# A change to a kernel

A Trainium2 kernel in raw Bass. Each change is traced through the code before it is run; then its result is given, and at the end why.

## The inputs

From the reference program:

~~~python
kernel_name = 'mk_macaron_d1_jaxref_r8_8a7b65'
~~~

The reference program's inputs, by name, type and shape:

~~~text
L0_attn_x: float32 [8, 512, 128]
L0_attn_miu_x: float32 [1, 1, 128]
L0_attn_lambda_: float32 [5, 1, 1, 128]
L0_attn_A_lora: float32 [128, 160]
L0_attn_B_lora: float32 [5, 32, 128]
L0_attn_td_miu: float32 [1, 1, 128]
L0_attn_td_A: float32 [128, 64]
L0_attn_td_B: float32 [64, 128]
L0_attn_u: float32 [2, 64]
L0_attn_Wr: float32 [128, 128]
L0_attn_Wk: float32 [128, 128]
L0_attn_Wv: float32 [128, 128]
L0_attn_Wg: float32 [128, 128]
L0_attn_Wo: float32 [128, 128]
L0_attn_gn_gamma: float32 [128]
L0_attn_gn_beta: float32 [128]
L0_ffn_ln1_w: float32 [128]
L0_ffn_ln1_b: float32 [128]
L0_ffn_w_qkv: float32 [128, 384]
L0_ffn_w_proj: float32 [128, 128]
L0_ffn_ln2_w: float32 [128]
L0_ffn_ln2_b: float32 [128]
L0_ffn_gate_w: float32 [128, 8]
L0_ffn_gate_b: float32 [8]
L0_ffn_w1: float32 [8, 128, 512]
L0_ffn_w2: float32 [8, 512, 128]
~~~

## The kernel

This version passes the check below. Parts that the changes do not touch are left out, as marked.

~~~python
from contextlib import ExitStack
import concourse.bass as bass
from concourse import mybir
F32 = mybir.dt.float32
BF16 = mybir.dt.bfloat16
I32 = mybir.dt.int32
ALU = mybir.AluOpType
ACT = mybir.ActivationFunctionType
AX_X = mybir.AxisListType.X
ds = bass.ds
P = 128
B, T = 8, 512
TOK = B * T
NT = TOK // P
TPB = T // P
H, DK = 16, 8
# ... lines 17 to 19 left out
SPLITS = 2
ROWS = SPLITS * SPLITS * DK
HALF = 64
MAXROW = HALF - SPLITS
# ... lines 24 to 29 left out
RING = 4
# ... lines 31 to 48 left out
def wait_apart(eng, passed, *waits):
    for sem, value in waits:
        eng.wait_ge(sem, value)
# ... lines 52 to 61 left out
def after(eng, sem, j, back=0, per=1):
    if not isinstance(j, int) or j - back >= 0:
        eng.wait_ge(sem, (j - back + 1) * per)
def after_same_parity(eng, sem, j, i, back=0, per=16):
    if not isinstance(j, int) or j - back >= 0:
        eng.wait_ge(sem, (j - back - i) * (per // 2) + per)
class LayerNorm:
    def __init__(self, nc, ctx, name, tiles, eps, width=P, bufs=1):
        self.nc, self.tiles, self.eps, self.width, self.bufs = nc, tiles, eps, width, bufs
# ... lines 71 to 87 left out
    def center(self, vec, n, src, i=0):
        v = self.nc.vector
        v.tensor_reduce(self.total[:], src, AX_X, ALU.add).then_inc(self.mean_step, 1)
        vec.wait_ge(self.mean_step, 2 * n + 1)
        v.tensor_scalar(self.mean[:], self.total[:], 1.0 / self.width, None, ALU.mult).then_inc(self.mean_step, 1)
# ... lines 93 to 99 left out
    def variance(self, vec, n, i=0):
# ... lines 101 to 104 left out
        v.tensor_reduce(self.square_sum[:], self.square[:], AX_X, ALU.add).then_inc(self.sum_step, 1)
        vec.wait_ge(self.sum_step, n + 1)
        v.tensor_scalar(self.var[:, i, :], self.square_sum[:], 1.0 / self.width, self.eps, ALU.mult,
                        ALU.add).then_inc(self.var_ready, 1)
# ... lines 109 to 113 left out
    def scale(self, pool, n, dst, i=0, *waits):
        self.power_(pool, n, i)
        wait_apart(pool, self.passed, (self.pool_step, n + 1), *waits)
        self.nc.gpsimd.tensor_tensor(dst, self.centered[i][:], self.wide(self.rstd[:, i, :]), ALU.mult).then_inc(self.done, 1)
    def scale_on_vector(self, vec, n, dst, i=0):
        vec.wait_ge(self.pool_step, n + 1)
        self.nc.vector.tensor_tensor(dst, self.centered[i][:], self.wide(self.rstd[:, i, :]), ALU.mult).then_inc(self.done, 1)
# ... lines 121 to 128 left out
def load_constants(nc, ctx, d, x_all, padding, xs):
# ... lines 130 to 157 left out
    sb("B_lora", [P, 4, P])
    sb("gn_w_half", [P, 1])
    sb("gn_b_half", [P, 1])
# ... lines 161 to 173 left out
    def load_late(sp, part):
        for dst, src in rest[part::LATE]:
            sp.dma_start(dst[:], src).then_inc(rest_loaded, 16)
        if part < E:
            sp.dma_start(s["w1"][:, part, :], d["L0_ffn_w1"][part]).then_inc(rest_loaded, 16)
            sp.dma_start(s["w2"][:, part, :, :],
                         d["L0_ffn_w2"][part].rearrange("(k c) d -> c k d", c=P)).then_inc(rest_loaded, 16)
        elif part == E:
            sp.dma_start(tiles_of(xs[E * (TOK + P):, :]), padding[:]).then_inc(zeroed, 16)
        elif part <= E + 4:
            f = part - E - 1
            at = slice(f * LORA, (f + 1) * LORA)
            sp.dma_start(s["B_lora"][at, f, :], d[a + "B_lora"][f]).then_inc(rest_loaded, 16)
# ... lines 187 to 189 left out
    with nc.Block() as block:
# ... lines 191 to 205 left out
        def _(pool):
            nc.gpsimd.memset(s["B_lora"][:], 0.0).then_inc(zeros_set, 1)
# ... lines 208 to 210 left out
def qkv_phase(nc, ps, s, x_all, z_all, v_all, qd, kd, load=None):
    with Phase(nc) as ctx:
# ... lines 213 to 230 left out
        v_kept, stored = sem("v_kept"), {k: [sem(k + "_stored0"), sem(k + "_stored1")] for k in "qk"}
        psT, psV = [ps[:, i, :] for i in range(2)], [ps[:, 6 + i, :] for i in range(2)]
        psX = {"q": [ps[:, 2 + i, :] for i in range(2)], "k": [ps[:, 4 + i, :] for i in range(2)]}
        with nc.Block() as block:
# ... lines 235 to 272 left out
            def _(act):
                a = nc.scalar
                def step(j, i, present):
                    o = 1 - i
                    if present(3):
                        for k in "qk":
                            after(act, made[k], j, 3)
                            after_same_parity(act, stored[k][o], j - 3, o, 2)
                            a.activation(parts[k][o][:, 0, :], psX[k][o], ACT.Copy).then_inc(high[k], 1)
# ... lines 282 to 285 left out
                    if present(2):
                        after(act, turned, j, 2)
                        after(act, made["v"], j, 4)
                        a.activation(hT[i][:], psT[i], ACT.Identity, bias=s["ln1_b"][:, 0:1],
                                     scale=s["ln1_w"][:, 0:1]).then_inc(h_ready, 1)
                    if present(3):
# ... lines 292 to 294 left out
                        a.activation(v_all[:, ds((j - 3) * ST, ST), :, 0:DK],
                                     psV[o].rearrange("p (t h d) -> p t h d", h=H, d=DK), ACT.Copy).then_inc(v_kept, 1)
                pipeline(act, SL, 3, step)
            @block.gpsimd
            def _(pool):
                g = nc.gpsimd
                def step(j, i, present):
# ... lines 302 to 304 left out
                    if present(1):
                        free = [] if isinstance(j, int) and j < 3 else [(turned, j - 2)]
# ... lines 307 to 333 left out
def attention_phase(nc, ps, s, v_all, y_all, qd, kd, load=None):
    with Phase(nc) as ctx:
# ... lines 336 to 339 left out
        PAIRS = GROUP // 2
# ... lines 341 to 364 left out
        RINGS, FIRST_RING = 3, 4
# ... lines 366 to 369 left out
        RING = []
# ... lines 371 to 392 left out
        with nc.Block() as block:
            @block.sync
            def _(sp):
# ... lines 396 to 407 left out
                def place(g, i, count):
                    sp.wait_ge(rows_kept, count)
                    for e in range(2):
                        at, rows = HALF * e + MAXROW, SPLITS * PAIRS * TPB
# ... lines 412 to 433 left out
            def _(pool):
# ... lines 435 to 457 left out
                def normalize(b, g, count):
# ... lines 459 to 461 left out
                    g_.tensor_tensor(y_all[:, ds(b * TPB, TPB), g * GROUP * DK:(g + 1) * GROUP * DK].rearrange(
                        "p q (h d) -> p q h d", h=GROUP), o_rows[:, :, :, 0:DK],
                        inv[:].unsqueeze(3).broadcast_to([P, TPB, GROUP, DK]), ALU.mult).then_inc(o_done, 1)
# ... lines 465 to 481 left out
            def _(pe):
# ... lines 483 to 490 left out
                def ring_free(b, g, first, last, *user):
                    G = NG * b + g
                    at = RING.index(user) - RINGS
# ... lines 494 to 540 left out
                def step(b, g, first, last):
# ... lines 542 to 544 left out
                    for u in range(TPB):
# ... lines 546 to 553 left out
                        def values(part):
# ... lines 555 to 560 left out
                            elif not (first and g == 0):
                                pv((g - 1) % NG, TPB - 1, unit - 1, part)
# ... lines 563 to 582 left out
                for part in range(2):
                    pv(NG - 1, TPB - 1, TPB * NG * B - 1, part)
                turn_o(NG * B)
            @block.scalar
            def _(act):
                a = nc.scalar
                def keep_rows(i, count):
                    act.wait_ge(rows_turned, count)
                    if not (isinstance(count, int) and count < 3):
                        act.wait_ge(rows_placed, PLACED * (count - 2))
                    a.activation(max_rows[i][0:NMAX, :], ring("m")[0:NMAX, 0:P], ACT.Copy).then_inc(rows_kept, 1)
                def keep_o(count):
                    act.wait_ge(pv_unit, TPB * count)
                    if not (isinstance(count, int) and count < 2):
                        act.wait_ge(o_turned, count - 1)
                    a.activation(oT[:], psO, ACT.Copy).then_inc(o_kept, 1)
                def copy_o(count):
                    act.wait_ge(o_turned, count)
                    if not (isinstance(count, int) and count == 1):
                        act.wait_ge(o_done, count - 1)
                    a.activation(o_rows[:], ring("o").rearrange("p (q h w) -> p q h w", q=TPB, h=GROUP)[:, :, :, 0:DK + 1],
                                 ACT.Copy).then_inc(o_copied, 1)
                keep_rows(0, 1)
                def step(b, g, first, last):
                    G = NG * b + g
                    for u in range(TPB):
# ... lines 609 to 615 left out
                        for n, h in enumerate(E_ORDER):
# ... lines 617 to 619 left out
                            a.activation(probs[u % 2][:, h, :], ring("e", u, n), ACT.Exp,
                                         scale=float(DK) ** -0.5).then_inc(e_read, 1)
# ... lines 622 to 625 left out
            def _(vec):
# ... lines 627 to 630 left out
                def reduce_pair(i, u, pair, group):
                    vec.wait_ge(s_ready, 8 * group + 2 * u + pair + 1)
                    if u == 0 and pair == 0 and not (isinstance(group, int) and group < 2):
# ... lines 634 to 650 left out
        self.sem, self.n = sem, 0
# ... lines 652 to 655 left out
def project_phase(nc, ps, s, x_all, z_all, rows, expert, first_row, xs):
    with Phase(nc) as ctx:
# ... lines 658 to 672 left out
        total, above, tiles, ends, delta = (sb("total", [P, E]), sb("above", [P, E, NT]), sb("tiles", [P, E]),
                                            sb("ends", [P, E]), sb("delta", [P, E]))
# ... lines 675 to 686 left out
        def tiles_in(j):
            return slice(j * ST, (j + 1) * ST)
        with nc.Block() as block:
# ... lines 690 to 748 left out
            def _(act):
                a = nc.scalar
                a.activation(rows[:, :, P:], s["token"][:].unsqueeze(2), ACT.Copy).then_inc(numbered, 1)
                for k in range(SL + 3):
                    if k < SL:
# ... lines 754 to 756 left out
                        a.activation(yT[k % 2][:], psY[k % 2], ACT.Copy).then_inc(y_kept, 1)
                    if k >= 3:
# ... lines 759 to 762 left out
                        a.activation(h2T[j % 2][:], psH[j % 2], ACT.Identity, bias=s["ln2_b"][:, 0:1],
                                     scale=s["ln2_w"][:, 0:1]).then_inc(h_kept, 1)
            @block.vector
            def _(vec):
# ... lines 767 to 772 left out
                steps.mark(v.tensor_scalar(base[:], c[:, 0:E], float(TOK + P), None, ALU.mult))
                for i in range(2):
                    steps.mark(v.memset(one_hot[i][:, ST:, :], 0.0))
                ready = steps.mark(v.tensor_scalar(edge[:], c[:, 0:NT], float(P), None, ALU.mult))
                vec.wait_ge(vector_step, ready)
                run_set = steps.mark(v.tensor_copy(run[0][:], base[:]))
                def add(j):
# ... lines 780 to 783 left out
                    v.tensor_tensor(x1[j % 3][:], z_all[:, tiles_in(j), :], psP[j % 2].rearrange("p (t c) -> p t c", c=P),
                                    ALU.add).then_inc(x1_ready, 1)
                def halve(j):
                    v.scalar_tensor_tensor(x_all[:, tiles_in(j), :], x1[j % 3][:], 0.5, x_all[:, tiles_in(j), :],
                                           ALU.mult, ALU.add).then_inc(halved, 1)
# ... lines 789 to 800 left out
                def variance(j, done):
# ... lines 802 to 804 left out
                    v.tensor_scalar(var[j % 2][:], moments[j % 2][:, :, 1], EPS, None, ALU.add).then_inc(var_ready, 1)
                def norm(j):
                    vec.wait_ge(rstd_ready, j + 1)
                    vec.wait_ge(y_turned, j + 1)
                    for q in range(ST):
                        last = v.tensor_scalar(rows[:, j * ST + q, 0:P], x1[j % 3][:, q, :], moments[j % 2][:, q, 0:1],
                                               rstd[j % 2][:, q:q + 1],
                                               ALU.subtract, ALU.mult)
                    last.then_inc(normed, 1)
                def logits(j):
                    vec.wait_ge(gated, j + 1)
                    return steps.mark(v.tensor_tensor(logit[:], psL[j % 2].rearrange("p (t e) -> p t e", e=E),
                                                      s["gate_b"][:].unsqueeze(1).broadcast_to([P, ST, E]), ALU.add))
# ... lines 818 to 823 left out
                def numbers(done):
                    vec.wait_ge(vector_step, done)
                    return steps.mark(v.tensor_tensor(equal[:], equal[:], indices, ALU.mult))
# ... lines 827 to 834 left out
                def places(j):
# ... lines 836 to 841 left out
                    added = steps.mark(v.tensor_tensor(place[:], r[:, 0:ST * E].rearrange("p (t e) -> p t e", e=E),
                                                       run[j % 2][:].unsqueeze(1).broadcast_to([P, ST, E]), ALU.add))
                    v.tensor_tensor(run[1 - j % 2][:], run[j % 2][:], r[:, ST * E:], ALU.add).then_inc(ranks_read, 1)
                    return added
                def own_places(j, done):
                    vec.wait_ge(vector_step, done)
                    return steps.mark(v.tensor_tensor(place[:], place[:], one_hot[j % 2][:, 0:ST, :], ALU.mult))
                def slots(j, done):
                    vec.wait_ge(vector_step, done)
                    return steps.mark(v.tensor_reduce(slot_f[:], place[:], AX_X, ALU.add))
# ... lines 852 to 854 left out
                for k in range(1, SL + 5):
                    a, n, l, p = k - 1, k - 2, k - 4, k - 5
                    adds, norms, picks, puts = a < SL, 0 <= n < SL, 0 <= l < SL, 0 <= p
                    if adds:
                        add(a)
# ... lines 860 to 895 left out
                done = steps.mark(v.tensor_reduce(tiles[:], above[:], AX_X, ALU.add))
                vec.wait_ge(vector_step, done)
                steps.mark(v.tensor_scalar(delta[:], tiles[:], -float(P), float(TOK + P), ALU.mult, ALU.add))
                done = steps.mark(v.tensor_tensor_scan(ends[:], s["ones"][:, 0:E], tiles[:], 0.0, ALU.mult, ALU.add))
# ... lines 900 to 903 left out
                done = steps.mark(v.tensor_reduce(crossed[:], over[:], AX_X, ALU.add))
                vec.wait_ge(vector_step, done)
                last = steps.mark(v.tensor_scalar(expert[:], crossed[:], float(E - 1), None, ALU.min))
                done = steps.mark(v.tensor_tensor(over[:], over[:], delta[:].unsqueeze(1).broadcast_to([P, SLOTS, E]), ALU.mult))
                vec.wait_ge(vector_step, done)
                done = steps.mark(v.tensor_reduce(row_f[:], over[:], AX_X, ALU.add))
                vec.wait_ge(vector_step, done)
                done = steps.mark(v.scalar_tensor_tensor(first_row[:], c[:, 0:SLOTS], float(P), row_f[:], ALU.mult, ALU.add))
                vec.wait_ge(vector_step, done)
            @block.gpsimd
            def _(pool):
# ... lines 915 to 921 left out
                def scale(j):
# ... lines 923 to 929 left out
                for k in range(1, SL + 6):
                    if k <= SL:
                        scale(k - 1)
# ... lines 933 to 935 left out
def expert_phase(nc, ps, s, expert, first_row, xs, ys):
    with Phase(nc) as ctx:
# ... lines 938 to 951 left out
        with nc.Block() as block:
# ... lines 953 to 993 left out
            def _(act):
                a = nc.scalar
                def step(j, i, present):
                    i %= 2
                    o = 1 - i
                    if present(0):
                        after(act, x_turned, j, 0)
                        after(act, first_done, j, 2)
                        a.activation(xT[i][:], psX[i][:, 0:P], ACT.Identity, bias=s["ln2_b"][:, 0:1],
                                     scale=s["ln2_w"][:, 0:1]).then_inc(xT_kept, 1)
# ... lines 1004 to 1009 left out
            def _(vec):
                v = nc.vector
                def step(j, slot, present):
# ... lines 1013 to 1018 left out
                    if present(2):
                        after(vec, second_done, j, 2)
                        if not isinstance(j, int) or j >= 2 + RING:
# ... lines 1022 to 1025 left out
            def _(pool):
                def step(j, slot, present):
                    if present(1):
                        tile, at = j - 1, (slot - 1) % RING
                        waits = [(x_loaded[at], (16 // RING) * (tile - at) + 16)]
                        if not isinstance(j, int) or tile >= RING:
                            waits.append((y_stored[at], (16 // RING) * (tile - at)))
                        wait_apart(pool, passed, *waits)
                        nc.gpsimd.tensor_copy(number[at][:], xt[at][:, P:]).then_inc(numbered, 1)
# ... lines 1035 to 1042 left out
def combine_phase(nc, x_all, y_all, ys, out):
    with Phase(nc) as ctx:
        y_loaded = [ctx.semaphore(f"y_loaded{j}") for j in range(SL)]
        added, stored = ctx.semaphore("added"), ctx.semaphore("stored")
        slices = [slice(j * ST, (j + 1) * ST) for j in range(SL)]
        with nc.Block() as block:
# ... lines 1049 to 1053 left out
            def _(vec):
                for j, here in enumerate(slices):
                    vec.wait_ge(y_loaded[j], 16)
                    nc.vector.scalar_tensor_tensor(x_all[:, here, :], y_all[:, here, :], 0.5, x_all[:, here, :],
                                                   ALU.mult, ALU.add).then_inc(added, 1)
# ... lines 1059 to 1070 left out
class Signal:
    def __init__(self, nc, ctx, name, per=1):
        self.sem, self.per = ctx.semaphore(name), per
    def wait(self, eng, b, k=None):
        eng.wait_ge(self.sem, self.per * b + (self.per if k is None else k) + 1)
    def at(self, b, k=None):
        return self.sem, self.per * b + (self.per if k is None else k) + 1
    def free(self, eng, b):
        if not isinstance(b, int) or b > 0:
            self.wait(eng, b, 0)
F_W, F_K, F_V, F_R, F_G = range(5)
LORA = 32
NH, HS = 2, 64
BLOCK = 32
DIAG_LEVELS = 5
LEVELS = 7
GN_EPS = 1e-5 * NH
def turn_phase(nc, ps, s, x_all, y_all, ys, zT):
    with Phase(nc) as ctx:
# ... lines 1090 to 1092 left out
        added, turned, kept, zero = (ctx.semaphore(n) for n in ("added", "r_turned", "r_kept", "r_zero"))
        with nc.Block() as block:
# ... lines 1095 to 1098 left out
            def _(vec):
                def step(j, i, present):
                    o = 1 - i
                    if present(0):
                        x = x_all[:, ds(j * ST, ST), :]
                        after_same_parity(vec, y_loaded[i], j, i)
                        nc.vector.scalar_tensor_tensor(x, y_all[:, ds(j * ST, ST), :], 0.5, x, ALU.mult,
                                                       ALU.add).then_inc(added, 1)
# ... lines 1107 to 1115 left out
            def _(act):
                def step(j, i, present):
# ... lines 1118 to 1120 left out
                    if present(1):
                        after(act, turned, j, 1)
                        nc.scalar.activation(zT[:, ds(j - 1, 1), 1:], ps[:, o:o + 1, :], ACT.Copy).then_inc(kept, 1)
# ... lines 1124 to 1141 left out
def recurrence_phase(nc, ps, s, x_all, zT):
    with Phase(nc) as ctx:
        def sb(name, shape, dt=F32):
            return ctx.enter_context(nc.sbuf_tensor(own(nc, "r_" + name), shape, dt))
        def two(name, shape, dt=F32):
            return [sb(f"{name}{i}", shape, dt) for i in range(2)]
        def signal(name, per=1):
            x = Signal(nc, ctx, "r_" + name, per)
            signals.append(x)
            return x
        signals = []
        passed = {e: ctx.semaphore("r_passed_" + e) for e in ("vec", "pool", "pe")}
        dxa, xm, lora, lora4 = sb("dxa", [P, T]), sb("xm", [P, T]), sb("lora", [P, T]), sb("lora4", [LORA, T])
        shift, mixed = two("shift", [P, T]), [sb(f"mixed{f}", [P, T]) for f in range(5)]
        td_hidden, rate, gate_tanh = sb("td_hidden", [HS, T]), sb("rate", [P, T]), sb("gate_tanh", [P, T])
        q0, k0, ru, v_rows, decay, gate = (two("q0", [P, T]), two("k0", [P, T]), two("ru", [P, T]),
                                           two("v_rows", [P, TPB, P]), two("decay", [P, T]), two("gate", [P, T]))
        qx, kx = two("qx", [P, T]), two("kx", [P, T])
        block_decay = [sb(f"block_decay{l}", [P, T >> l]) for l in range(1, LEVELS + 1)]
        q_factor = [sb(f"q_factor{l}", [P, T >> (l + 1), 2]) for l in range(LEVELS)]
        k_factor = [sb(f"k_factor{l}", [P, T >> (l + 1), 2]) for l in range(LEVELS)]
        diag = sb("diag", [P, NH, TPB, BLOCK])
        aT = sb("aT", [P, NH, TPB, P])
        kT = sb("kT", [P, TPB, P])
        state = [sb(f"state{c}", [P, P]) for c in range(1, TPB)]
        gn = LayerNorm(nc, ctx, "gn", TPB * NH, GN_EPS, HS)
        yn, yg, ygT = sb("yn", [P, TPB, P]), sb("yg", [P, T]), sb("ygT", [P, T])
        dxa_ready, xm_ready, shift_ready = signal("dxa_ready"), signal("xm_ready"), signal("shift_ready", 5)
        lora_made, lora_kept, miu_made, mixed_ready = (
            signal("lora_made"), signal("lora_kept", 2), signal("miu_made", 5), signal("mixed_ready", 5))
        td_made, td_kept, w_made, rate_ready, decay_ready = (
            signal("td_made"), signal("td_kept"), signal("w_made"), signal("rate_ready"), signal("decay_ready"))
        k_made, r_made, v_made, g_made = signal("k_made"), signal("r_made"), signal("v_made"), signal("g_made")
        k_kept, r_kept, ru_kept, v_kept, gt_kept, g_kept = (
            signal("k_kept"), signal("r_kept"), signal("ru_kept"), signal("v_kept"), signal("gt_kept"), signal("g_kept"))
        factors, chain = signal("factors", LEVELS), signal("chain", LEVELS)
        q_next, k_next = signal("q_next", LEVELS), signal("k_next", LEVELS)
# ... lines 1179 to 1185 stand in the diff
        def batches(eng, **parts):
            def run(b, i, *wanted):
                for kind, part in ORDER:
                    here = parts.get(f"{kind}_{part}")
                    if here is not None and kind in wanted:
                        here(*{"scan": (b, i), "mix": (b + 1, 1 - i), "tail": (b - 1, 1 - i), "next": (b + 2, i)}[kind])
            run(-2, 0, "next")
            run(-1, 1, "mix", "next")
            run(0, 0, "scan", "mix", "next")
            with eng.Fori(0, B // 2 - 2) as pair:
                run(2 * pair + 1, 1, "scan", "mix", "tail", "next")
                run(2 * pair + 2, 0, "scan", "mix", "tail", "next")
            run(B - 3, 1, "scan", "mix", "tail", "next")
            run(B - 2, 0, "scan", "mix", "tail")
            run(B - 1, 1, "scan", "tail")
            run(B, 0, "tail")
        started, halved = ctx.semaphore("r_started"), ctx.semaphore("r_halved")
        with nc.Block() as block:
            @block.gpsimd
            def _(pool):
                g = nc.gpsimd
                gn.start(pool)
# ... lines 1208 to 1215 stand in the diff
            @block.vector
            def _(vec):
                nc.vector.tensor_scalar(s["gn_w_half"][:], s["gn_w"][:], 0.5, None, ALU.mult).then_inc(halved, 1)
                nc.vector.tensor_scalar(s["gn_b_half"][:], s["gn_b"][:], 0.5, None, ALU.mult).then_inc(halved, 1)
                vec.wait_ge(halved, 2)
        with nc.Block() as block:
            @block.vector
            def _(vec):
                v = nc.vector
                def next_xm(b, i):
                    x = zT[:, ds(b, 1), 1:].rearrange("p a t -> p (a t)")
                    before = zT[:, ds(b, 1), 0:T].rearrange("p a t -> p (a t)")
                    shift_ready.free(vec, b)
                    v.tensor_tensor(dxa[:], before, x, ALU.subtract).then_inc(dxa_ready.sem, 1)
                    dxa_ready.wait(vec, b)
                    lora_made.free(vec, b)
                    v.scalar_tensor_tensor(xm[:], dxa[:], s["miu_x"][:, 0:1], x, ALU.mult, ALU.add).then_inc(xm_ready.sem, 1)
                def mix_shift(f):
                    def part(b, i):
                        miu_made.wait(vec, b, f + 1)
                        if f >= 2:
                            mixed_ready.wait(vec, b, f - 1)
                        else:
                            mixed_ready.free(vec, b)
                        v.scalar_tensor_tensor(shift[f % 2][:], ps[:, MIU_BANK[f], :], s["lambda"][:, f:f + 1], dxa[:],
                                               ALU.add, ALU.mult).then_inc(shift_ready.sem, 1)
                    return part
                def mix_r(b, i):
                    r_kept.wait(vec, b)
                    if not isinstance(b, int) or b >= 2:
                        level_made.free(vec, b - 1)
                    v.tensor_scalar(ru[i][:], q0[i][:], s["u"][:, 0:1], None, ALU.mult).then_inc(ru_kept.sem, 1)
                def mix_g(b, i):
                    gt_kept.wait(vec, b)
                    if not isinstance(b, int) or b >= 2:
                        ygT_ready.free(vec, b - 1)
                    v.scalar_tensor_tensor(gate[i][:], gate_tanh[:], 1.0, ps[:, G_BANK, :], ALU.add,
                                           ALU.mult).then_inc(g_kept.sem, 1)
                def mix_chain(b, i):
                    decay_ready.wait(vec, b)
                    for l in range(LEVELS):
                        src = decay[i] if l == 0 else block_decay[l - 1]
                        pairs = src[:].rearrange("p (n two) -> p n two", two=2)
                        if l:
                            chain.wait(vec, b, l)
                        else:
                            factors.free(vec, b)
                            state_step.free(vec, b)
                        v.tensor_tensor(block_decay[l][:], pairs[:, :, 0], pairs[:, :, 1], ALU.mult).then_inc(chain.sem, 1)
# ... lines 1265 to 1267 left out
                def next_q(b, i, l):
                    src = q0[i] if l == 0 else qx[l % 2]
                    dst = qx[(l + 1) % 2]
                    factors.wait(vec, b, l + 1)
                    if l == 0:
                        r_kept.wait(vec, b)
                        y_made.free(vec, b)
                        q_next.free(vec, b)
                    else:
                        q_next.wait(vec, b, l)
                        if l <= DIAG_LEVELS:
                            level_made.wait(vec, b, l + 1)
                        else:
                            far_made.wait(vec, b, 1)
                    m = 1 << l
                    v.tensor_tensor(dst[:].rearrange("p (k m) -> p k m", m=m), src[:].rearrange("p (k m) -> p k m", m=m),
                                    q_factor[l][:].rearrange("p n two -> p (n two)").unsqueeze(2).broadcast_to([P, T // m, m]),
                                    ALU.mult).then_inc(q_next.sem, 1)
                def scan_level(l):
                    def part(b, i):
                        keep_level(b, l)
                        next_q(b, i, l)
                    return part
                def scan_far(b, i):
                    next_q(b, i, DIAG_LEVELS + 1)
# ... lines 1293 to 1309 stand in the diff
                def tail_norm(b, i):
                    gn.variance(vec, b)
                def tail_turn(b, i):
                    yn_turned.wait(vec, b)
                    ygT_ready.free(vec, b)
                    v.tensor_scalar(yg[:], ps[:, YT_BANK, :], s["gn_w_half"][:, 0:1], s["gn_b_half"][:, 0:1], ALU.mult,
                                    ALU.add).then_inc(yg_ready.sem, 1)
                    yg_ready.wait(vec, b)
                    out_made.free(vec, b)
                    v.tensor_tensor(ygT[:], yg[:], gate[i][:], ALU.mult).then_inc(ygT_ready.sem, 1)
                def tail_out(b, i):
                    out_made.wait(vec, b)
                    here = x_all[:, ds(b * TPB, TPB), :]
                    v.tensor_tensor(here, here, ps[:, OUT_BANK, :].rearrange("p (t c) -> p t c", c=P),
                                    ALU.add).then_inc(x_added.sem, 1)
                def keep_level(b, l):
                    wait_apart(vec, passed["vec"], level_made.at(b, l + 1), level_kept.at(b, l), near_kept.at(b, 0))
                    v.copy_predicated(diag[:], s["level_masks"][:, l, :].unsqueeze(1).unsqueeze(1).broadcast_to([P, NH, TPB, BLOCK]),
                                      ps[:, LEVEL_BANK:LEVEL_BANK + NH, 0:TPB * BLOCK].rearrange("p h (c w) -> p h c w", c=TPB)
                                      ).then_inc(level_kept.sem, 1)
                batches(vec, next_xm=next_xm, **{f"mix_shift{f}": mix_shift(f) for f in range(5)}, mix_r=mix_r,
                        mix_g=mix_g, mix_chain=mix_chain, scan_start=scan_start, **{f"scan_level{l}": scan_level(l) for l in range(1, DIAG_LEVELS + 1)},
                        scan_far=scan_far, scan_state=scan_state, scan_y=scan_y,
                        tail_norm=tail_norm, tail_turn=tail_turn, tail_out=tail_out)
                x_added.wait(vec, B - 1)
            @block.gpsimd
            def _(pool):
                g = nc.gpsimd
                users = (td_made, k_made, v_made, r_made, g_made)
                def mix_mixed(f):
                    def part(b, i):
                        x = zT[:, ds(b, 1), 1:].rearrange("p a t -> p (a t)")
                        wait_apart(pool, passed["pool"], shift_ready.at(b, f + 1), users[f].at(b, 0))
                        g.tensor_tensor(mixed[f][:], shift[f % 2][:], x, ALU.add).then_inc(mixed_ready.sem, 1)
                    return part
                def next_k(b, i, l):
# ... lines 1346 to 1348 left out
                    if l == 0:
                        k_kept.wait(pool, b)
                        kT_made.free(pool, b)
                    else:
                        k_next.wait(pool, b, l)
                        if l <= DIAG_LEVELS:
                            level_made.wait(pool, b, l + 1)
# ... lines 1356 to 1358 left out
                    g.tensor_tensor(dst[:].rearrange("p (k m) -> p k m", m=m), src[:].rearrange("p (k m) -> p k m", m=m),
                                    k_factor[l][:].rearrange("p n two -> p (n two)").unsqueeze(2).broadcast_to([P, T // m, m]),
                                    ALU.mult).then_inc(k_next.sem, 1)
# ... lines 1362 to 1365 left out
                def tail_norm(b, i):
                    gn.scale(pool, b, yn[:].rearrange("p c (h w) -> p (c h) w", w=HS))
                batches(pool, **{f"mix_mixed{f}": mix_mixed(f) for f in range(5)}, mix_first_k=scan_level(0),
# ... lines 1369 to 1371 left out
            def _(act):
                a = nc.scalar
                def mix_lora(b, i):
                    lora_made.wait(act, b)
                    miu_made.free(act, b)
                    a.activation(lora[:], ps[:, 0, :], ACT.Tanh).then_inc(lora_kept.sem, 1)
                    a.activation(lora4[:], ps[0:LORA, 1, :], ACT.Tanh).then_inc(lora_kept.sem, 1)
                def mix_td(b, i):
                    td_made.wait(act, b)
                    w_made.free(act, b)
                    a.activation(td_hidden[:], ps[0:HS, TD_BANK, :], ACT.Tanh).then_inc(td_kept.sem, 1)
                def mix_rate(b, i):
                    w_made.wait(act, b)
                    decay_ready.free(act, b)
                    a.activation(rate[:], ps[:, W_BANK, :], ACT.Exp, bias=s["td_miu"][:, 0:1]).then_inc(rate_ready.sem, 1)
                    rate_ready.wait(act, b)
                    if not isinstance(b, int) or b >= 2:
                        factors.free(act, b - 1)
                        chain.free(act, b - 1)
                    a.activation(decay[i][:], rate[:], ACT.Exp, scale=-1.0).then_inc(decay_ready.sem, 1)
                def mix_k(b, i):
                    k_made.wait(act, b)
                    if not isinstance(b, int) or b >= 2:
                        level_made.free(act, b - 1)
                        k_next.free(act, b - 1)
                        q_next.free(act, b - 1)
                        y_made.free(act, b - 1)
                    a.activation(k0[i][:], ps[:, K_BANK, :], ACT.Copy).then_inc(k_kept.sem, 1)
                def mix_v(b, i):
                    v_made.wait(act, b)
                    a.activation(v_rows[i][:].rearrange("p c w -> p (c w)"), ps[:, V_BANK, :], ACT.Copy).then_inc(v_kept.sem, 1)
                def mix_r(b, i):
                    r_made.wait(act, b)
                    a.activation(q0[i][:], ps[:, R_BANK, :], ACT.Copy).then_inc(r_kept.sem, 1)
                def mix_g(b, i):
                    g_made.wait(act, b)
                    g_kept.free(act, b)
                    a.activation(gate_tanh[:], ps[:, G_BANK, :], ACT.Tanh, scale=0.5).then_inc(gt_kept.sem, 1)
                def mix_chain(b, i):
                    for l in range(LEVELS):
                        src = decay[i] if l == 0 else block_decay[l - 1]
                        pairs = src[:].rearrange("p (n two) -> p n two", two=2)
                        if l:
                            chain.wait(act, b, l)
                        else:
                            decay_ready.wait(act, b)
                            q_next.free(act, b)
                            k_next.free(act, b)
                        a.activation(q_factor[l][:, :, 1], pairs[:, :, 0], ACT.Copy)
                        a.activation(k_factor[l][:, :, 0], pairs[:, :, 1], ACT.Copy).then_inc(factors.sem, 1)
                def scan_keys(b, i):
                    kT_made.wait(act, b)
                    kv_made.free(act, b)
                    a.activation(kT[:].rearrange("p c w -> p (c w)"), ps[:, KT_BANK, :], ACT.Copy).then_inc(kT_kept.sem, 1)
                    far_made.wait(act, b)
                    y_made.free(act, b)
                    bank = LEVEL_BANK
                    far = ps[:, bank:bank + NH, :].rearrange("p h (c t) -> p h c t", c=TPB)
                    for at, to in ((slice(0, 32), slice(32, 64)), (slice(64, 96), slice(96, 128)), (slice(0, 64), slice(64, 128))):
                        a.activation(aT[at, :, :, to], far[at, :, :, to], ACT.Copy).then_inc(far_kept.sem, 1)
                    level_kept.wait(act, b)
                    for q in range(P // BLOCK):
                        at = slice(q * BLOCK, (q + 1) * BLOCK)
                        a.activation(aT[at, :, :, at], diag[at, :, :, :], ACT.Copy).then_inc(near_kept.sem, 1)
                def scan_y(b, i):
                    gn.squares(act, b)
                batches(act, mix_lora=mix_lora, mix_td=mix_td, mix_rate=mix_rate, mix_k=mix_k, mix_v=mix_v, mix_r=mix_r,
                        mix_g=mix_g, mix_chain=mix_chain, scan_keys=scan_keys, scan_y=scan_y)
            @block.tensor
            def _(pe):
                t = nc.tensor
                def project(b, bank, weights, f, made, rows=P):
                    mixed_ready.wait(pe, b, f + 1)
                    t.matmul(ps[0:rows, bank, :], weights, mixed[f][:], start=True, stop=True).then_inc(made.sem, 1)
                def mix_lora(b, i):
                    xm_ready.wait(pe, b)
                    g_kept.free(pe, b)
                    shift_ready.free(pe, b)
# ... lines 1450 to 1471 stand in the diff
                def mix_rate(b, i):
                    td_kept.wait(pe, b)
                    shift_ready.wait(pe, b, F_V + 1)
                    t.matmul(ps[:, W_BANK, :], s["td_B"][:], td_hidden[:], start=True, stop=True).then_inc(w_made.sem, 1)
                def mix_k(b, i):
                    shift_ready.wait(pe, b, F_R + 1)
                    project(b, K_BANK, s["WkT"][:], F_K, k_made)
                def mix_v(b, i):
                    mixed_ready.wait(pe, b, F_V + 1)
                    for c in range(TPB):
# ... lines 1482 to 1484 left out
                def mix_r(b, i):
                    shift_ready.wait(pe, b, F_G + 1)
                    project(b, R_BANK, s["WrT"][:], F_R, r_made)
                def mix_g(b, i):
                    rate_ready.wait(pe, b)
                    project(b, G_BANK, s["WgT"][:], F_G, g_made)
                def level(b, i, l):
                    if l == 0:
                        needs = [ru_kept.at(b), k_kept.at(b)]
                        q, k = ru[i], k0[i]
                    elif l == 1:
                        needs = [r_kept.at(b), level_kept.at(b, 1)]
                        q, k = q0[i], k0[i]
                    else:
                        needs = [q_next.at(b, l - 1), k_next.at(b, l - 1), level_kept.at(b, l)]
                        q, k = qx[(l - 1) % 2], kx[(l - 1) % 2]
                    wait_apart(pe, passed["pe"], *needs)
                    for c in range(TPB):
                        for block_ in range(P // BLOCK):
                            for h in range(NH):
                                at = slice(h * HS, (h + 1) * HS)
                                tok = slice(c * P + block_ * BLOCK, c * P + (block_ + 1) * BLOCK)
                                last = t.matmul(ps[block_ * BLOCK:(block_ + 1) * BLOCK, LEVEL_BANK + h, c * BLOCK:(c + 1) * BLOCK],
                                                k[at, tok], q[at, tok], start=True, stop=True)
                    last.then_inc(level_made.sem, 1)
# ... lines 1510 to 1513 left out
                def scan_far(b, i):
                    bank = LEVEL_BANK
                    for half in (BLOCK, 2 * BLOCK):
                        l = 5 if half == BLOCK else 6
                        wait_apart(pe, passed["pe"], q_next.at(b, l), k_next.at(b, l), level_kept.at(b))
                        q, k = qx[l % 2], kx[l % 2]
                        for c in range(TPB):
                            for first in range(0, P, 2 * half):
                                for h in range(NH):
                                    at = slice(h * HS, (h + 1) * HS)
                                    last = t.matmul(ps[first:first + half, bank + h, c * P + first + half:c * P + first + 2 * half],
                                                    k[at, c * P + first:c * P + first + half],
                                                    q[at, c * P + first + half:c * P + first + 2 * half],
                                                    start=True, stop=True)
                        last.then_inc(far_made.sem, 1)
                def scan_keys(b, i):
                    k_next.wait(pe, b, LEVELS)
                    x_added.free(pe, b)
                    for c in range(TPB):
                        last = t.transpose(ps[:, KT_BANK, c * P:(c + 1) * P], kx[LEVELS % 2][:, c * P:(c + 1) * P], s["ident"][:])
                    last.then_inc(kT_made.sem, 1)
                def scan_state(b, i):
                    kT_kept.wait(pe, b)
                    v_kept.wait(pe, b)
                    yg_ready.free(pe, b)
                    for c in range(TPB - 1):
                        last = t.matmul(ps[:, KV_BANK, c * P:(c + 1) * P], kT[:, c, :], v_rows[i][:, c, :], start=True, stop=True)
                    last.then_inc(kv_made.sem, 1)
                def scan_y(b, i):
                    far_kept.wait(pe, b)
                    near_kept.wait(pe, b)
                    q_next.wait(pe, b, LEVELS)
# ... lines 1546 to 1556 stand in the diff
                    for c in range(TPB):
                        last = t.transpose(ps[:, YT_BANK, c * P:(c + 1) * P], yn[:, c, :], s["ident"][:])
                    last.then_inc(yn_turned.sem, 1)
                def tail_out(b, i):
                    ygT_ready.wait(pe, b)
                    for c in range(TPB):
# ... lines 1563 to 1569 stand in the diff
                        tail_turn=tail_turn, tail_out=tail_out)
MIU_BANK = (2, 3, 0, 1, 2)
TD_BANK, W_BANK, K_BANK, V_BANK, R_BANK, G_BANK = 3, 0, 1, 3, 2, 0
LEVEL_BANK = 4
KT_BANK, KV_BANK, Y_BANK, YT_BANK, OUT_BANK = 6, 7, 6, 7, 6
ORDER = (("scan", "start"), ("mix", "lora"), ("tail", "norm"), ("scan", "level1"), ("mix", "shift0"),
         ("mix", "mixed0"), ("scan", "level2"), ("mix", "shift1"), ("tail", "turn"), ("mix", "mixed1"),
         ("scan", "level3"), ("mix", "shift2"), ("tail", "out"), ("mix", "td"), ("mix", "mixed2"), ("scan", "level4"),
         ("mix", "shift3"), ("mix", "rate"), ("scan", "level5"), ("mix", "shift4"), ("next", "xm"), ("scan", "far"),
         ("mix", "mixed3"), ("mix", "k"), ("scan", "keys"), ("mix", "mixed4"), ("mix", "v"), ("scan", "state"),
# ... lines 1580 to 1584 left out
        ps = ctx.enter_context(nc.psum_tensor("ps", [P, 8, 512], F32))
# ... lines 1586 to 1647 left out
~~~

## The check

Each version is built for the chip and then run in the instruction-level simulator with its race detector on. The run must end, and the outputs must be finite and agree with the reference within bounds. A version can fail by a data race, a semaphore race, a deadlock, NaN or inf, wrong values, a read of memory that it has not written, or a refusal by the build. The simulator fills memory that was never written with NaN and refuses most reads of bytes that still belong to an earlier tile.

## Change 1, to the kernel above

~~~diff
--- before.py
+++ after.py
@@ -1179,7 +1179,7 @@
         level_made, level_kept = signal("level_made", DIAG_LEVELS + 1), signal("level_kept", DIAG_LEVELS + 1)
         far_made, far_kept, near_kept = signal("far_made", 2), signal("far_kept", 3), signal("near_kept", BLOCK // 8)
         kT_made, kT_kept, kv_made, state_step = (
-            signal("kT_made"), signal("kT_kept"), signal("kv_made"), signal("state_step", 2 * (TPB - 1)))
+            signal("kT_made"), signal("kT_kept"), signal("kv_made"), signal("state_step", TPB - 1))
         y_made, yn_turned, yg_ready, ygT_ready, out_made, x_added = (
             signal("y_made"), signal("yn_turned"), signal("yg_ready"), signal("ygT_ready"), signal("out_made"),
             signal("x_added"))
@@ -1208,8 +1208,7 @@
                 for x in signals:
                     pool.sem_inc(x.sem, 1)
                 n = 0
-                for x, value in ([(diag, 0.0), (aT, 0.0)] + [(x, 0.0) for x in state]
-                                 + [(x, 1.0) for x in q_factor + k_factor]):
+                for x, value in ([(diag, 0.0), (aT, 0.0)] + [(x, 1.0) for x in q_factor + k_factor]):
                     g.memset(x[:], value).then_inc(started, 1)
                     n += 1
                 pool.wait_ge(started, n)
@@ -1293,17 +1292,13 @@
                 def scan_state(b, i):
                     kv_made.wait(vec, b)
                     for c in range(1, TPB):
-                        for h in range(NH):
-                            at = slice(h * HS, (h + 1) * HS)
-                            kv = ps[at, KV_BANK, (c - 1) * P + h * HS:(c - 1) * P + (h + 1) * HS]
-                            n = 2 * (c - 1) + h
-                            if c == 1:
-                                v.tensor_copy(state[0][at, at], kv).then_inc(state_step.sem, 1)
-                            else:
-                                state_step.wait(vec, b, n - 1)
-                                v.scalar_tensor_tensor(state[c - 1][at, at], state[c - 2][at, at],
-                                                       block_decay[LEVELS - 1][at, c - 1:c], kv, ALU.mult,
-                                                       ALU.add).then_inc(state_step.sem, 1)
+                        kv = ps[:, KV_BANK, (c - 1) * P:c * P]
+                        if c == 1:
+                            v.tensor_copy(state[0][:], kv).then_inc(state_step.sem, 1)
+                        else:
+                            state_step.wait(vec, b, c - 1)
+                            v.scalar_tensor_tensor(state[c - 1][:], state[c - 2][:], block_decay[LEVELS - 1][:, c - 1:c], kv,
+                                                   ALU.mult, ALU.add).then_inc(state_step.sem, 1)
                 def scan_y(b, i):
                     y_made.wait(vec, b)
                     gn.center(vec, b, ps[:, Y_BANK, :].rearrange("p (n w) -> p n w", w=HS))
@@ -1450,22 +1445,18 @@
                     t.matmul(ps[:, 0, :], s["A_lora"][:, 0:P], xm[:], start=True, stop=True)
                     k_kept.free(pe, b)
                     t.matmul(ps[0:LORA, 1, :], s["A_lora"][:, P:], xm[:], start=True, stop=True).then_inc(lora_made.sem, 1)
-                def mix_shift(f):
-                    def part(b, i):
-                        if f == 0:
-                            lora_kept.wait(pe, b)
-                            r_kept.free(pe, b)
-                            ru_kept.free(pe, b)
-                        elif f == 1:
-                            v_kept.free(pe, b)
-                        elif f == 4:
-                            shift_ready.wait(pe, b, 1)
-                        if f == 4:
-                            lhsT, rhs = s["B_lora4"][:], lora4[:]
-                        else:
-                            lhsT, rhs = s["B_lora"][:, f, :], lora[:]
-                        t.matmul(ps[:, MIU_BANK[f], :], lhsT, rhs, start=True, stop=True).then_inc(miu_made.sem, 1)
-                    return part
+                def mix_shift0(b, i):
+                    lora_kept.wait(pe, b)
+                    r_kept.free(pe, b)
+                    ru_kept.free(pe, b)
+                    v_kept.free(pe, b)
+                    for f in range(4):
+                        at = slice(f * LORA, (f + 1) * LORA)
+                        t.matmul(ps[:, MIU_BANK[f], :], s["B_lora"][at, f, :], lora[at, :],
+                                 start=True, stop=True).then_inc(miu_made.sem, 1)
+                def mix_shift4(b, i):
+                    shift_ready.wait(pe, b, 1)
+                    t.matmul(ps[:, MIU_BANK[4], :], s["B_lora4"][:], lora4[:], start=True, stop=True).then_inc(miu_made.sem, 1)
                 def mix_td(b, i):
                     shift_ready.wait(pe, b, F_K + 1)
                     project(b, TD_BANK, s["td_A"][:], F_W, td_made, HS)
@@ -1546,11 +1537,14 @@
                     for c in range(TPB):
                         to = c * P
                         if c:
-                            state_step.wait(pe, b, 2 * c)
-                            t.matmul(ps[:, Y_BANK, to:to + P], qx[LEVELS % 2][:, to:to + P], state[c - 1][:], start=True, stop=False)
+                            state_step.wait(pe, b, c)
                         for h in range(NH):
+                            at = slice(h * HS, (h + 1) * HS)
+                            if c:
+                                t.matmul(ps[:, Y_BANK, to + h * HS:to + (h + 1) * HS], qx[LEVELS % 2][at, to:to + P],
+                                         state[c - 1][at, at], start=True, stop=False)
                             last = t.matmul(ps[:, Y_BANK, to + h * HS:to + (h + 1) * HS], aT[:, h, c, :],
-                                            v_rows[i][:, c, h * HS:(h + 1) * HS], start=(c == 0), stop=(c == 0 or h == NH - 1))
+                                            v_rows[i][:, c, h * HS:(h + 1) * HS], start=(c == 0), stop=True)
                     last.then_inc(y_made.sem, 1)
                 def tail_turn(b, i):
                     gn.wait_done(pe, b)
@@ -1563,7 +1557,7 @@
                         last = t.matmul(ps[:, OUT_BANK, c * P:(c + 1) * P], ygT[:, c * P:(c + 1) * P], s["WoT"][:],
                                         start=True, stop=True)
                     last.then_inc(out_made.sem, 1)
-                batches(pe, mix_lora=mix_lora, **{f"mix_shift{f}": mix_shift(f) for f in range(5)}, mix_td=mix_td,
+                batches(pe, mix_lora=mix_lora, mix_shift0=mix_shift0, mix_shift4=mix_shift4, mix_td=mix_td,
                         mix_rate=mix_rate, mix_k=mix_k, mix_v=mix_v, mix_r=mix_r, mix_g=mix_g,
                         scan_start=scan_start, **{f"scan_level{l}": scan_level(l) for l in range(1, DIAG_LEVELS + 1)},
                         scan_far=scan_far, scan_keys=scan_keys, scan_state=scan_state, scan_y=scan_y,
~~~

### Trace

1. Hunks in order.
 - `state_step` goes from `2 * (TPB - 1)` = 6 to `TPB - 1` = 3 counts per batch.
 - The `started` list loses the three `state` memsets.
 - Vector `scan_state` does one full [128,128] operation per `c` instead of two diagonal [64,64] ones, reading KV_BANK 7.
 - Tensor `mix_shift(f)` becomes `mix_shift0` (f = 0..3, 32-row operands, banks 2, 3, 0, 1) and `mix_shift4` (bank 2).
 - Tensor `scan_y` replaces the 128-row state product by a 64-row one per head into Y_BANK 6, with new waits and start/stop flags.
 - The `batches(pe, ...)` call drops the keywords `mix_shift1`, `mix_shift2` and `mix_shift3`.

2. Counts of `state_step`. `pool.sem_inc(x.sem, 1)` seeds the value 1. Each batch adds 3, for c = 1, 2, 3. `wait(vec, b, c - 1)` asks for 3b + c. At b = 0, c = 2 it asks 2, which is the seed plus the copy; c = 3 asks 3. At b = 4, c = 3 it asks 15 = 1 + 12 + 2. The tensor side, `state_step.wait(pe, b, c)`, asks 3b + c + 1: 2, 3, 4 at b = 0 and 22, 23, 24 at b = 7. `state_step.free(vec, b)` in `mix_chain` asks 3b + 1, all steps of b - 1. Every target agrees with its producer.

3. Setup. Does removing the memsets leave unwritten bytes or a stuck wait? `n` is counted in the same loop, so `pool.wait_ge(started, n)` follows the shorter list. `state[0][:]` is wholly written by `tensor_copy`, `state[1][:]` and `state[2][:]` wholly by `scalar_tensor_tensor`, and each is read only after its count. No byte of `state` is read before a write.

4. Operands of `scan_state`. `kv = ps[:, KV_BANK, (c - 1) * P:c * P]` covers columns 0:128, 128:256 and 256:384. The KV matmuls write exactly `c * P:(c + 1) * P` for c = 0..2 on 128 partitions, so all of it was written, and `kv_made` orders it. There is one PSUM tensor input and one SBUF tensor input, with a [P,1] scalar `block_decay[6][:, c-1:c]`; `T >> 7` = 4 columns suffices. The off-diagonal quarters now hold cross-head sums. They are products of finite keys and values carried with a decay of at most one; whether they are ever used is settled in step 6.

5. Reuse of `state`. Batch b + 1 overwrites it after `kv_made.wait(vec, b + 1)`. On tensor those KV matmuls follow `scan_y(b)` in program order, and the Trainium skill's TensorE page states that matmuls start and complete in program order, row tiles included. Hence the reads of batch b are over.

6. Arithmetic of `scan_y`. The new product takes `qx[LEVELS % 2][at, to:to + P]` and `state[c - 1][at, at]`, both starting at partition 0 or 64. It gives 128 tokens by 64 channels for head h. With a zero off-diagonal the old 128-row product gave the same sum. Every read is `[at, at]`, so the cross-head quarters of step 4 are never read.

7. Accumulation bits. Does `start=True` for h = 1 destroy head 0? At c = 1, head 0 starts on columns 128:192, then `aT` adds with start=False and closes. Head 1 then starts on 192:256, clearing the bank's bits but no data, and its `aT` adds. Head 0 gets no further matmul. At c = 3 the columns are 384:448 and 448:512, in the same order. At c = 0 each head is a single start=True write. No two groups are open together.

8. Row tiles in one bank. Heads 0 and 1 use rows 0:64 and 64:128 and both write bank 6 on all quadrants. The Trainium skill's PSUM page warns that different row tiles writing one bank × quadrant at once collide. Issue order at c = 1: rows 0:64, then all 128 rows (`aT`), then rows 64:128, then all 128 rows. At c = 2 rows 0:64 again follow a 128-row matmul. The two half tiles are never neighbours, and the full-array matmul occupies both row groups, so it cannot run beside either half in separate rows. How a full-height matmul orders against a half tile in other tiling modes is not spelled out in the skill; the shared rows are the ground here. This is a residual risk rather than a shown collision.

9. LoRA products. For f = 0..3, `s["B_lora"][at, f, :]` and `lora[at, :]` start at 0, 32, 64, 96, allowed row positions on the skill's TensorE page. The loads fill exactly those `at` rows for index f. The old version multiplied the remaining rows by zero, so the sums agree. The outputs go to banks 2, 3, 0, 1, all distinct, so four adjacent row tiles never share a bank. Each increments `miu_made` in order; with f = 4 that makes 5 per batch.

10. Early writes. Is each bank free by `mix_shift0`?
 - Bank 2: `r_kept.free` covers the last reader of batch b - 1.
 - Bank 3: `v_kept.free` was moved here from f = 1; td's read precedes the V write through the tensor queue's earlier waits and the scalar order.
 - Bank 0: `g_kept.free` was passed in `mix_lora`, and `lora_kept.wait(pe, b)` asks both tanh reads of batch b.
 - Bank 1: `k_kept.free` was passed, and the second tanh read is covered by that same wait.

 Later overwriters keep theirs: td waits for shift 2, rate for shift 3, K for shift 4, R for shift 5. `mix_shift4` waits `shift_ready` 1, so vector has finished f = 0's read of bank 2. `lora4` was ready since `lora_kept`.

11. Could the earlier `v_kept.free` close a cycle? It asks for batch b - 1's V copy, whose matmul is issued in the previous `run` on tensor, and scalar needs only `v_made` there. At b = 0 it is skipped. Vector's waits `miu_made.wait(vec, b, f + 1)` are met sooner. `parts.get` returns None for shift1..3 on tensor and skips them. No cycle appears.

12. Weighing. Counts, initial contents, bank reuse and accumulation all hold. The riskiest new access is the pair of 64-row writes into Y_BANK; the line that closes it is the 128-row `aT[:, h, c, :]` matmul between them. Some doubt remains about how strictly mixed row tiles are judged, and it would show as a bank conflict. The forecast is a pass.

Verdict before the run: it passes the check (chance of passing: 83 in 100).

### Result

The version failed with a data race.

~~~text
PsumBankConflict: PSUM bank conflict (core 0): PE WRITE(ps) and the earlier PE WRITE(ps) both use PSUM bank 6, partitions 0-31, and nothing orders them: the earlier instruction is PE instruction #3106 and engine PE is only synchronized with PE instructions through #3101. PSUM collision: two Tensor Engine matmuls from different row tiles (stationary operands at SBUF partitions 0 and 64, tiling mode 64x128) write the same PSUM bank quadrant (partitions 0-127 and 0-127) without ordering. The PE array runs different row tiles of one tiling mode concurrently; on trn2 this is NRT error 1004 (PSUM_COLLISION) at 4 or more fp32 columns per matmul and silently wrong sums at 1-2 columns.
Prior Instruction I-9344 :  PE Matmult wait:S[r_state_step_7058]>=2 out=[dt.float32@ps_set+3200:[[4096, 128], [1, 64]]] in=[dt.float32@r_state1_7002_set:[[128, 64], [1, 64]], dt.float32@r_qx1_6975_set+128:[[512, 64], [1, 128]]] start_tensor_calc=True stop_tensor_calc=False tile_size=(64, 128) tile_position=(0, 0) 
Current Instruction I-9346 :  PE Matmult out=[dt.float32@ps_set+3264:[[4096, 128], [1, 64]]] in=[dt.float32@r_state1_7002_set+8256:[[128, 64], [1, 64]], dt.float32@r_qx1_6975_set+32896:[[512, 64], [1, 128]]] start_tensor_calc=True stop_tensor_calc=False tile_size=(64, 128) tile_position=(64, 0) 
~~~

## Trying a fix

Step 8 raised this hazard but dismissed it wrongly. Both outputs lie in bank 6: 3200 is 6 * 512 + 128 and 3264 is 64 columns later, so these are the c = 1 products of heads 0 and 1. The prior one, #3106, uses rows 0:64, the current one rows 64:128. PE is synchronized only through #3101. The full-height `aT` matmul between them supplies no completion wait, and c = 2 would switch back from rows 64:128. The split into `state[c - 1][at, at]` products set this off. A repair needs a completion wait at every switch. Taking all c of one head first leaves one switch per batch, which a second `y_made` count can order. The LoRA row tiles use four distinct banks and need no such wait.

~~~diff
--- before.py
+++ after.py
@@ -1182,5 +1182,5 @@
             signal("kT_made"), signal("kT_kept"), signal("kv_made"), signal("state_step", TPB - 1))
         y_made, yn_turned, yg_ready, ygT_ready, out_made, x_added = (
-            signal("y_made"), signal("yn_turned"), signal("yg_ready"), signal("ygT_ready"), signal("out_made"),
+            signal("y_made", NH), signal("yn_turned"), signal("yg_ready"), signal("ygT_ready"), signal("out_made"),
             signal("x_added"))
         def batches(eng, **parts):
@@ -1535,16 +1535,17 @@
                     near_kept.wait(pe, b)
                     q_next.wait(pe, b, LEVELS)
-                    for c in range(TPB):
-                        to = c * P
-                        if c:
-                            state_step.wait(pe, b, c)
-                        for h in range(NH):
-                            at = slice(h * HS, (h + 1) * HS)
+                    for h in range(NH):
+                        at = slice(h * HS, (h + 1) * HS)
+                        if h:
+                            y_made.wait(pe, b, h)
+                        for c in range(TPB):
+                            to = c * P
                             if c:
+                                state_step.wait(pe, b, c)
                                 t.matmul(ps[:, Y_BANK, to + h * HS:to + (h + 1) * HS], qx[LEVELS % 2][at, to:to + P],
                                          state[c - 1][at, at], start=True, stop=False)
                             last = t.matmul(ps[:, Y_BANK, to + h * HS:to + (h + 1) * HS], aT[:, h, c, :],
                                             v_rows[i][:, c, h * HS:(h + 1) * HS], start=(c == 0), stop=True)
-                    last.then_inc(y_made.sem, 1)
+                        last.then_inc(y_made.sem, 1)
                 def tail_turn(b, i):
                     gn.wait_done(pe, b)
~~~

Head 0's last matmul raises `y_made` to 2b + 2, and head 1 waits for exactly that, so no rows 64:128 product overlaps a rows 0:64 one. Printed full and free waits scale to 2b + 3 and 2b + 1 through `per`. The next batch is separated by the reads of `Y_BANK` and `x_added`. Each accumulation pair stays adjacent. The remaining risks are a left-out use of the raw count and a fault the conflict hid; both look small. Chance of passing: 90 in 100.

The patched version passed the check.

The run confirms that the second `y_made` count orders the two heads; the patched version was not run on a chip. The patch cures the fault and keeps the change whole. Head 1's c = 0 `aT` matmul waits although only its c = 1 product needs to. "A repair needs a completion wait at every switch" is too strict: writing the two heads' products to different banks, or going back to the 128-row product with zeroed off-diagonal quarters, would also remove the conflict. "leaves one switch per batch" omits the return to head 0 in the next batch, which `x_added` orders.

## Why change 1 failed

The rule that decides the case stands in the message and on the Trainium skill's PSUM page: matmuls from different row tiles of one tiling mode may not write one bank and quadrant at the same time, and software has to order them. Disjoint columns do not help, and the checker does not count a full-height matmul in between as an order.

Before the change, one 128-row matmul with `state[c - 1][:]` served both heads. The zeroed off-diagonal quarters made that sum right, so `scan_y` had no row tiles to order.

On a chip the page gives error 1004 for overlapping row tiles. Whether the full-height matmul would in fact keep them apart there was not run.

The trace in hindsight. Step 8 found the right pair and closed it wrongly: "The two half tiles are never neighbours, and the full-array matmul occupies both row groups". It took an intervening matmul of another tiling mode for an order between the half tiles. The PSUM page leaves the synchronization of row tiles to software. In the failing version `state_step.wait(pe, b, c)` stands outside the `h` loop, so no wait separates the two heads.

Step 5 leaned on matmuls starting and completing in program order, "row tiles included". That serves the reuse of `state`, but does not remove the bank rule, since row tiles run concurrently.

A contrast was printed: `level` and `scan_far` also use 64-row operands by head, yet write `LEVEL_BANK + h` and `bank + h`, so the heads do not share a bank. Step 9 applied just that test to banks 2, 3, 0, 1; the patched version keeps those matmuls and passes. Step 12 repeated the error of step 8 by calling the `aT[:, h, c, :]` matmul "the line that closes it"; it named the bank conflict as residual doubt but still forecast a pass.

Step 2 also has a slip that does not bear on the fault: by its own formula 3b + c + 1, the tensor waits at b = 7 ask 23, 24 and 25, not "22, 23, 24". The producer reaches these counts, so its conclusion stands.

Step 6 is wrong that the cross-head quarters "are never read". Only the reads in `scan_y` are `[at, at]`; `scan_state` reads `state[c - 2][:]` whole and carries the quarters into the next state. Each element goes only into its own position, so they never reach the output.

To carry over. Where matmuls of one tiling mode use row tiles at different start partitions, as after a split by head, check that they write different PSUM banks or different 32-partition quadrants, or that a wait for the earlier one's completion or an explicit drain stands between them. A full-height matmul issued in between does not count as that order for this checker.
